# A change to a kernel

A Trainium2 kernel in raw Bass. Each change is traced through the code before it is run; then its result is given, and at the end why.

## The inputs

From the reference program:

~~~python
kernel_name = 'mk_vit_tower_postln_d2_tok_img1024_r4_203a34'
~~~

The reference program's inputs, by name, type and shape:

~~~text
x: float32 [4, 1, 512, 256]
L0_tok_w_qkv: float32 [768, 256]
L0_tok_b_qkv: float32 [768]
L0_tok_w_out: float32 [256, 256]
L0_tok_b_out: float32 [256]
L0_attn_wq: float32 [256, 256]
L0_attn_wk: float32 [256, 256]
L0_attn_wv: float32 [256, 256]
L0_attn_wg: float32 [256, 256]
L0_attn_wo: float32 [256, 256]
L0_ffn_router_weight: float32 [8, 256]
L0_ffn_router_bias: float32 [8]
L0_ffn_gate_up_proj: float32 [8, 256, 1024]
L0_ffn_gate_up_bias: float32 [8, 1024]
L0_ffn_down_proj: float32 [8, 512, 256]
L0_ffn_down_bias: float32 [8, 256]
L1_attn_Wq: float32 [256, 272]
L1_attn_bq: float32 [272]
L1_attn_Wk: float32 [256, 256]
L1_attn_bk: float32 [256]
L1_attn_Wv: float32 [256, 256]
L1_attn_bv: float32 [256]
L1_attn_Wo: float32 [256, 256]
L1_attn_bo: float32 [256]
L1_attn_qn_w: float32 [16]
L1_attn_kn_w: float32 [16]
L1_ffn_gate_w: float32 [8, 256]
L1_ffn_expert_bias: float32 [8]
L1_ffn_w_up: float32 [8, 352, 256]
L1_ffn_w_down: float32 [8, 256, 352]
L1_ffn_shared_w_up: float32 [352, 256]
L1_ffn_shared_w_down: float32 [256, 352]
~~~

## The kernel

This version passes the check below. Parts that the changes do not touch are left out, as marked.

~~~python
from contextlib import ExitStack
import numpy as np
import concourse.bass as bass
from concourse import mybir
F32 = mybir.dt.float32
BF16 = mybir.dt.bfloat16
I32 = mybir.dt.int32
U32 = mybir.dt.uint32
ALU = mybir.AluOpType
ACT = mybir.ActivationFunctionType
AX_X = mybir.AxisListType.X
P = 128
B = 4
S = 512
D = 256
H = 16
HD = D // H
KD = D // P
TT = S // P
NT = B * TT
HG = H // 4
Q_PART = (0, 0, 0, 1, 1, 2)
K_PART = (0, 1, 2, 0, 1, 0)
SK = HD * len(Q_PART)
E = 8
FI = 512
LIMIT = 7.0
HID = 352
HIDP = 384
# ... lines 30 to 36 stand in the diff
RMS_EPS = 1e-6
class Chain:
    def __init__(self, eng, sem):
        self.eng, self.sem, self.n = eng, sem, 0
    def mark(self, ins):
        ins.then_inc(self.sem, 1)
        self.n += 1
        return self.n
    def wait(self, n=None):
        self.eng.wait_ge(self.sem, self.n if n is None else n)
def semaphores(nc, ctx, prefix):
    taken = []
    def sem(name):
        taken.append(nc.alloc_semaphore(prefix + name))
        return taken[-1]
    def give_back():
        nc.clear_and_free_semaphores(taken)
        nc.all_engine_barrier()
    ctx.callback(give_back)
    return sem
def spread(ap, shape):
    return ap.broadcast_to(shape)
def attention_order(kind):
    softmax = kind != "ret"
    if kind == "tok":
        prepare = [(3, "qk", 0), (5, "qk", 2), (7, "qk", 1), (9, "qk", 3)]
    elif kind == "ret":
        prepare = [(0, "turn_h", 0), (0, "turn_h", 1)] + [(1 + t, "rows", t) for t in range(TT)]
        prepare += [(6 + i, "qk", f) for i, f in enumerate((0, 2, 1, 3))]
    else:
        prepare = [(t, "combine", t) for t in range(TT)] + [(4, "deviation_in", 0)]
        prepare += [(5 + t // 2, "normalise_in", t) for t in range(TT)] + [(7, "fetch", t) for t in range(TT)]
        prepare += [(7, "turn_h", 0), (7, "turn_h", 1)] + [(8 + t, "rows", t) for t in range(TT)]
        prepare += [(9 + t, "square", t) for t in range(TT)] + [(12, "root", 0)]
        prepare += [(13 + t // 2, "norm", t) for t in range(TT)]
        prepare += [(15 + i, "qk", f) for i, f in enumerate((0, 2, 1, 3))]
    prepare += [(h + 1, "split", f) for h, what, f in prepare if what == "qk"]
    prepare = sorted(prepare, key=lambda x: (x[0], x[1] != "split"))
    length = prepare[-1][0] + 1
    finish = [(2 + t, "turn_o", t) for t in range(TT)] + [(7 + k, "turn_back", k) for k in range(KD)]
    if kind == "rms":
        finish += [(8 + u, "add_bias", u) for u in range(2)]
# ... lines 79 to 83 left out
    lead = LEAD if softmax else 0
# ... lines 85 to 89 left out
    for u in range(-lead, B * H):
# ... lines 91 to 93 left out
        if softmax and u + lead < B * H:
# ... lines 95 to 107 left out
        fill += [(what, bb, i) for bb in range(ahead, B) for at, what, i in prepare if at == u - H * (bb - ahead)]
# ... lines 109 to 115 left out
    items += [("values", B - 1, TT * (HG - 1) + i) for i in range(TT)]
    items += [(what, B - 2, i) for at, what, i in finish if at >= H]
    items += [(what, B - 1, i) for _, what, i in finish]
    return items
def attention_weights(nc, kind, ctx, dram, sem):
# ... lines 121 to 126 left out
    w["first"] = [room("w_in", [P, KD, nw], dram[f"{kind}_w_in"].rearrange("(k p) n -> p k n", p=P))]
    w["rest"] = [room("w_o", [P, KD, D], dram[f"{kind}_w_o"].rearrange("(k p) n -> p k n", p=P))]
    if kind == "tok":
        w["first"].append(room("bias_qk", [P, 4], dram["tok_b_qk"]))
        w["rest"].append(room("bias_v", [P, D], dram["tok_b_v"].partition_broadcast(P)))
    if kind == "rms":
        w["first"] += [room("bias_in", [P, nw], dram["rms_b_in"].partition_broadcast(P)),
                       room("norm_w", [P, 2], dram["rms_norm_w"])]
    if kind == "ret":
        w["first"] += [room(x, [P, TT, 32 * 8], dram[x].rearrange("(t p) r -> p t r", p=P)) for x in ("cos", "sin")]
# ... lines 137 to 146 left out
def attention(nc, kind, env, dram):
    tok, ret, rmsn = kind == "tok", kind == "ret", kind == "rms"
    softmax = not ret
    htok, ident = env["htok"], env["ident"]
# ... lines 151 to 165 left out
    with ExitStack() as ctx:
        def sb(name, shape, dt=F32):
            return ctx.enter_context(nc.sbuf_tensor(f"{kind}_{name}", shape, dt))
        def ps(name, shape, dt=F32):
            return ctx.enter_context(nc.psum_tensor(f"{kind}_{name}", shape, dt))
        sem = semaphores(nc, ctx, f"{kind}_")
# ... lines 172 to 194 left out
        if not tok:
# ... lines 196 to 202 left out
            mv = sb("mv", [P, NT, 2])
            rstd = sb("rstd", [P, NT])
# ... lines 205 to 220 left out
        first_in = w["first_in"], 16 * len(w["first"])
        rest_in = w["rest_in"], 16 * len(w["rest"])
        x_in = [sem(f"x_in{i}") for i in range(2)]
        fetched = [sem(f"fetched{t}") for t in range(TT)] if rmsn else []
# ... lines 225 to 263 left out
        stats_ready = sem("stats_ready")
        normed = sem("normed")
# ... lines 266 to 290 left out
        def _(sp):
# ... lines 292 to 318 left out
            if ours:
                load_weights(sp, w, "first")
# ... lines 321 to 326 left out
            assert len(spare) <= B * H
            begun = set()
            late = []
            for what, b, i in order:
# ... lines 331 to 334 left out
                if what == "values_in" and tok and i == TT - 1 and b + 2 < B:
# ... lines 336 to 356 left out
        def _(pool):
# ... lines 358 to 364 left out
            for what, b, i in order:
                n = nth[what, b, i]
                if what == "fetch" and b + 1 < B:
                    if b >= 0:
                        pool.wait_ge(combined, TT * b + i + 1)
                    for k in range(2):
# ... lines 371 to 373 left out
                        ).then_inc(fetched[i], 16)
                if what == "deviation_in":
# ... lines 376 to 378 left out
                    chain.mark(pool.tensor_scalar(rstd_in[:, :], mv_in[:, :, 1], 1.0, LN_EPS, ALU.mult, ALU.add))
                    chain.wait()
                    pool.tensor_tensor(rstd_in[:, :], rstd_in[:, :], half[:, 0:TT], ALU.pow).then_inc(rstd_in_ready, 1)
                if what == "rows" and ret:
# ... lines 383 to 387 left out
                    chain.mark(pool.tensor_tensor(r[:, :, 0, :], a[:, :, 0, :], z[:, :, 1, :], ALU.subtract))
                    pool.tensor_tensor(r[:, :, 1, :], a[:, :, 1, :], z[:, :, 0, :], ALU.add).then_inc(rot_ready, 1)
                    chain.wait()
                    pool.wait_ge(rot_ready, n + 1)
                if what == "split":
                    pool.wait_ge(part1_ready, n + 1)
                    pool.tensor_tensor(parts[:, n % 2, 2, :], left[:, n % 2, :], parts[:, n % 2, 1, :],
                                       ALU.subtract).then_inc(parts_ready, 1)
                if what == "turn_max":
# ... lines 397 to 400 left out
                    chain.mark(pool.tensor_copy(mparts[:, 0, :], a))
                    chain.wait()
                    chain.mark(pool.tensor_tensor(r, a, mparts[:, 0, :], ALU.subtract))
                    chain.wait()
                    chain.mark(pool.tensor_copy(mparts[:, 1, :], r))
                    chain.wait()
                    pool.tensor_tensor(mparts[:, 2, :], r, mparts[:, 1, :], ALU.subtract).then_inc(mparts_ready, 1)
# ... lines 408 to 412 left out
                if what == "add_bias":
                    y = htok[:, TT * b + 2 * i:TT * b + 2 * i + 2, :]
# ... lines 415 to 419 left out
                if what == "deviation":
                    t = TT * b
                    pool.wait_ge(stats_ready, t + TT)
                    chain.mark(pool.tensor_scalar(rstd[:, t:t + TT], mv[:, t:t + TT, 1], 1.0, LN_EPS,
                                                  ALU.mult, ALU.add))
                    chain.wait()
                    pool.tensor_tensor(rstd[:, t:t + TT], rstd[:, t:t + TT], half[:, 0:TT],
                                       ALU.pow).then_inc(rstd_ready, 1)
        @block.tensor
        def _(pe):
# ... lines 430 to 440 left out
            def turn_h(b, k):
# ... lines 442 to 444 left out
                for t in range(TT):
                    mm = pe.transpose(dst[:, P * t:P * t + P], htok[:, TT * b + t, P * k:P * k + P], ident[:, :])
# ... lines 447 to 568 left out
            def turn_r(b, k):
                if k == 0:
                    pe.wait_ge(normed, TT * (b + 1))
                dst = use_out("turn_r", b, k)
                for t in range(TT):
                    mm = pe.transpose(dst[:, P * t:P * t + P], htok[:, TT * b + t, P * k:P * k + P], ident[:, :])
# ... lines 575 to 589 left out
        def _(act):
            act.wait_ge(*first_in)
            for what, b, i in order:
# ... lines 593 to 605 left out
                if what == "root":
# ... lines 607 to 610 left out
                    act.activation(rms[:, 0, :, :].rearrange("p t a -> p (t a)"),
                                   ssq[:, :, :].rearrange("p t a -> p (t a)"), ACT.Sqrt,
# ... lines 613 to 670 left out
        def _(dve):
# ... lines 672 to 674 left out
            for what, b, i in order:
                n = nth[what, b, i]
                if what == "combine":
                    dve.wait_ge(fetched[i], 16 * 2 * (b + 1))
                    y = htok[:, TT * b + i, :]
                    for k in range(2):
                        chain.mark(dve.scalar_tensor_tensor(out=y, in0=got[:, i, k, :],
                                                            scalar=back["weight"][:, TT * b + i, k:k + 1], in1=y,
                                                            op0=ALU.mult, op1=ALU.add))
                        chain.wait()
                    chain.mark(dve.bn_stats(stats[:, :], y))
                    chain.wait()
                    dve.bn_aggr(mv_in[:, i, :], stats[:, :]).then_inc(combined, 1)
                    dve.wait_ge(combined, n + 1)
                if what == "normalise_in":
                    dve.wait_ge(rstd_in_ready, b + 1)
                    y = htok[:, TT * b + i, :]
                    dve.tensor_scalar(y, y, mv_in[:, i, 0:1], rstd_in[:, i:i + 1], ALU.subtract,
                                      ALU.mult).then_inc(rows_in, 1)
                if what == "values_in" and n == 0:
                    dve.wait_ge(*rest_in)
                if what == "rows":
# ... lines 697 to 702 left out
                    else:
# ... lines 704 to 707 left out
                        dve.tensor_tensor(quad(xcos[:, :]), quad(src), both(cos[:, i, :]), ALU.mult)
                        dve.tensor_tensor(quad(xsin[:, :]), quad(src), both(sin[:, i, :]),
                                          ALU.mult).then_inc(rows_ready, 1)
# ... lines 711 to 716 left out
                if what == "norm":
                    if i == 0:
                        dve.wait_ge(roots_ready, b + 1)
                    chain.mark(dve.reciprocal(rms[:, 1, i, :], rms[:, 0, i, :]))
                    chain.wait()
                    r = spread(rms[:, 1, i, :].rearrange("p (a o) -> p a o", o=1), [P, 32, HD])
                    dve.tensor_tensor(heads(rot[:, i, :]), heads(rot[:, i, :]), r, ALU.mult).then_inc(rot_ready, 1)
                if what == "qk":
# ... lines 725 to 729 left out
                    if tok:
                        dve.scalar_tensor_tensor(out=left[:, n % 2, :], in0=src, scalar=bias_qk[:, i:i + 1], in1=part0,
                                                 op0=ALU.add, op1=ALU.subtract).then_inc(left_ready, 1)
                    elif rmsn:
                        dve.scalar_tensor_tensor(out=left[:, n % 2, :], in0=src, scalar=norm_w[:, i // 2:i // 2 + 1],
                                                 in1=part0, op0=ALU.mult, op1=ALU.subtract).then_inc(left_ready, 1)
                    else:
                        dve.tensor_tensor(left[:, n % 2, :], src, part0, ALU.subtract).then_inc(left_ready, 1)
# ... lines 738 to 744 left out
                if what == "turn_max":
# ... lines 746 to 749 left out
                    dve.tensor_scalar(negm[:, 0, :], src[0:H * TT // 2, 0:P], -1.0, None, ALU.mult).then_inc(negm_ready, 1)
# ... lines 751 to 762 left out
                if what == "scores" and ret and i % 2 == 0:
# ... lines 764 to 768 left out
                    dve.tensor_tensor(prob[:, hh % P_SLOTS, 0:S].rearrange("p (t n) -> p t n", n=P),
                                      score[:, 0, 0, :].rearrange("p (t n) -> p t n", n=P),
                                      spread(causal[:, :].rearrange("p (t n) -> p t n", t=1), [P, TT, P]),
                                      ALU.mult).then_inc(prob_diag, 1)
                if what == "turn_o":
# ... lines 774 to 777 left out
                    if ret:
                        dve.wait_ge(gate_ready, n + 1)
                        dve.tensor_tensor(heads(otok[:, i, :]), o[:, :, 0:HD], heads(gate[:, b % 2, i, :]),
                                          ALU.mult).then_inc(otok_ready, 1)
                        continue
                    r = rden[:, i, :]
                    if rmsn:
                        dve.wait_ge(gate_ready, n + 1)
                        chain.mark(dve.tensor_tensor(r, o[:, :, HD], gate[:, b % 2, i, :], ALU.mult))
                        chain.wait()
                        dve.reciprocal(r, r).then_inc(rden_step, 1)
                    else:
                        dve.reciprocal(r, o[:, :, HD]).then_inc(rden_step, 1)
                    dve.wait_ge(rden_step, n + 1)
                    dve.tensor_tensor(heads(otok[:, i, :]), o[:, :, 0:HD],
                                      spread(r.rearrange("p (h o) -> p h o", o=1), [P, H, HD]),
                                      ALU.mult).then_inc(otok_ready, 1)
                if what == "project_o":
                    dve.wait_ge(out_filled, out_at[what, b, i] + 1)
                    t = TT * b + 2 * i
                    y = htok[:, t:t + 2, :]
# ... lines 799 to 806 left out
                if what == "stats":
                    dve.wait_ge(y_ready, 2 * b + i // 2 + 1)
                    chain.mark(dve.bn_stats(stats[:, :], htok[:, TT * b + i, :]))
                    chain.wait()
                    dve.bn_aggr(mv[:, TT * b + i, :], stats[:, :]).then_inc(stats_ready, 1)
                    dve.wait_ge(stats_ready, n + 1)
                if what == "layernorm":
                    t = TT * b + i
                    dve.wait_ge(rstd_ready, b + 1)
                    dve.tensor_scalar(htok[:, t, :], htok[:, t, :], mv[:, t, 0:1], rstd[:, t:t + 1],
                                      ALU.subtract, ALU.mult).then_inc(normed, 1)
# ... lines 818 to 821 left out
def moe(nc, layer, env, dram):
    first = layer == 0
    htok, ident = env["htok"], env["ident"]
    rows_in, rows_out = dram[f"slots{layer}"], dram[f"results{layer}"]
    XT = F32 if first else BF16
    with ExitStack() as outer:
        def sbo(name, shape, dt=F32):
            return outer.enter_context(nc.sbuf_tensor(f"m{layer}_{name}", shape, dt))
# ... lines 830 to 832 left out
        if first:
# ... lines 834 to 841 left out
        with ExitStack() as ctx:
            def sb(name, shape, dt=F32):
                return ctx.enter_context(nc.sbuf_tensor(f"r{layer}_{name}", shape, dt))
            def ps(name, shape, dt=F32):
                return ctx.enter_context(nc.psum_tensor(f"r{layer}_{name}", shape, dt))
# ... lines 847 to 854 left out
            choice = sb("choice", [P, NT, E]) if not first else score
# ... lines 856 to 875 left out
            places = ps("places", [P, S])
            counts = ps("counts", [P, S])[:, 0:E]
            sofar = sb("sofar", [P, 2, NT, E])
            if first:
# ... lines 880 to 923 left out
            def _(sp):
                if first:
# ... lines 926 to 929 left out
                if not first:
# ... lines 931 to 935 left out
                        src = dram["m1_w_up" if up else "m1_w_dn"][e].rearrange("(k p) n -> p k n", p=P)
                        sp.dma_start(raw[:, i % 2, 0:n].rearrange("p (k n) -> p k n", k=KD if up else HC),
                                     src).then_inc(raw_in[i % 2], 16)
                else:
                    for dst, src in down:
                        sp.dma_start(dst, src).then_inc(down_in, 16)
                    sp.wait_ge(weights_in, 16 * len(late))
            @block.tensor
            def _(pe):
                def turn(b):
                    for k in range(KD):
                        u = KD * b + k
                        if u >= 2:
                            pe.wait_ge(ht_ready, u - 1)
                        for t in range(TT):
                            mm = pe.transpose(turned[:, u % 2, P * t:P * t + P], htok[:, TT * b + t, P * k:P * k + P],
                                              ident[:, :])
                        mm.then_inc(turned_filled, 1)
                def shared_up(b):
                    pe.wait_ge(ht_ready, KD * (b + 1))
                    if b == 0:
                        pe.wait_ge(weights_in, 16 * len(late))
                    for c in range(HC):
                        u = HC * b + c
                        if u >= 2:
                            pe.wait_ge(relu_ready, u - 1)
                        for k in range(KD):
                            mm = pe.matmul(shup[:, u % 2, :], s_up[:, k, P * c:P * c + P],
                                           hT[:, k, S * b:S * b + S], start=(k == 0), stop=(k == KD - 1))
                        mm.then_inc(up_filled, 1)
                def shared_down(b):
                    pe.wait_ge(hid_ready, HC * (b + 1))
                    for i in range(2):
                        u = 2 * b + i
                        if u >= 2:
                            pe.wait_ge(dn_read, u - 1)
                        for t in range(2):
                            for c in range(HC):
                                mm = pe.matmul(shdn[:, u % 2, D * t:D * t + D],
                                               hid[:, b % 2, c, P * (2 * i + t):P * (2 * i + t) + P],
                                               s_dn[:, c, :], start=(c == 0), stop=(c == HC - 1))
# ... lines 977 to 983 stand in the diff
                pe.wait_ge(ones_set, 1)
                flat = lambda a: a.rearrange("p n e -> p (n e)")
                pe.matmul(places[:, 0:NT * E], before[:, :], flat(both[:, :, :]), start=True, stop=False)
                pe.wait_ge(sofar_ready, 1)
# ... lines 988 to 993 stand in the diff
                        if n >= 2:
                            pe.wait_ge(bcast_read, n - 1)
                        pe.matmul(bcast[:, n % 2, 0:width], spread(ident[0:E, e:e + 1], [E, P]),
                                  brows[:, at:at + width], start=True, stop=True).then_inc(bcast_filled, 1)
                if not first:
                    for b in range(B):
                        if b + 1 < B:
                            shared_up(b + 1)
                        if b + 2 < B:
                            turn(b + 2)
                        shared_down(b)
            @block.scalar
            def _(act):
                if first:
                    act.wait_ge(logits_ready, 1)
                act.activation(score[:, :, :].rearrange("p n e -> p (n e)"),
                               logit[:, :, :].rearrange("p n e -> p (n e)"),
                               ACT.Exp if first else ACT.Sigmoid).then_inc(exp_ready, 1)
                if first:
                    for n, (e, at, width) in enumerate(spans):
                        dst = b_gu[:, e, at:at + width] if at < 2 * FI else b_dn[:, e, :]
                        act.wait_ge(bcast_filled, n + 1)
                        act.activation(dst, bcast[:, n % 2, 0:width], ACT.Copy).then_inc(bcast_read, 1)
                if not first:
                    def take(u):
                        act.wait_ge(turned_filled, u + 1)
                        b, k = u // KD, u % KD
                        act.activation(hT[:, k, S * b:S * b + S], turned[:, u % 2, :], ACT.Copy).then_inc(ht_ready, 1)
                    def cast(i):
                        e, up = i // 2, i % 2 == 0
                        n = KD * HIDP if up else HC * D
                        act.wait_ge(raw_in[i % 2], 16 * (i // 2 + 1))
                        dst = (w_up if up else w_dn)[:, e, :, :].rearrange("p k n -> p (k n)")
                        act.activation(dst, raw[:, i % 2, 0:n], ACT.Copy).then_inc(cast_done, 1)
                    def relu(b):
                        for c in range(HC):
                            act.wait_ge(up_filled, HC * b + c + 1)
                            if b >= 2 and c == 0:
# ... lines 1032 to 1044 stand in the diff
            def _(pool):
                pool.memset(ones[:, :], 1.0).then_inc(ones_set, 1)
                pool.wait_ge(slots_ready, 1)
                pool.wait_ge(*env["slots_cleared"][layer])
                for n in range(NT):
                    if not first:
                        pool.wait_ge(scaled_ready, n + 1)
                    for k in range(2):
                        src = htok[:, n, :] if first else scaled[:, n, k, :]
                        pool.indirect_dma_start(rows_in, bass.IndirectOffsetOnAxis(ap=slot[:, n, k:k + 1], axis=0),
                                                src, None).then_inc(sent, 16)
                pool.wait_ge(sent, 16 * 2 * NT)
            @block.vector
            def _(dve):
                chain = Chain(dve, dve_step)
                def then(ins):
                    chain.mark(ins)
                    chain.wait()
                def over_tiles(ap):
                    return spread(ap.rearrange("p (n e) -> p n e", n=1), [P, NT, E])
                def over_experts(ap, n=NT):
                    return spread(ap.rearrange("p (n e) -> p n e", e=1), [P, n, E])
                dve.wait_ge(*env["tables_in"])
                if first:
                    then(dve.tensor_tensor(logit[:, :, :], logit[:, :, :], over_tiles(rb[:, :]), ALU.add))
                    then(dve.tensor_reduce(top[:, :], logit[:, :, :], AX_X, ALU.max))
                    dve.tensor_tensor(logit[:, :, :], logit[:, :, :], over_experts(top[:, :]),
                                      ALU.subtract).then_inc(logits_ready, 1)
                    dve.wait_ge(exp_ready, 1)
                    then(dve.tensor_reduce(total[:, :], score[:, :, :], AX_X, ALU.add))
                    then(dve.reciprocal(total[:, :], total[:, :]))
                    then(dve.tensor_tensor(score[:, :, :], score[:, :, :], over_experts(total[:, :]), ALU.mult))
                else:
                    dve.wait_ge(exp_ready, 1)
                    then(dve.tensor_tensor(choice[:, :, :], score[:, :, :], over_tiles(rb[:, :]), ALU.add))
                for n in range(NT):
                    chain.mark(dve.max(max8[:, n, :], choice[:, n, :]))
                chain.wait()
                for n in range(NT):
                    chain.mark(dve.max_index(idx8[:, n, :], max8[:, n, :], choice[:, n, :]))
                chain.wait()
                for k in range(2):
                    chain.mark(dve.tensor_copy(idxf[:, k, :], idx8[:, :, k]))
                chain.wait()
                for k in range(2):
                    chain.mark(dve.tensor_tensor(pick[:, k, :, :], over_tiles(iota[:, 0:E]),
                                                 over_experts(idxf[:, k, :]), ALU.is_equal))
                chain.wait()
# ... lines 1093 to 1103 left out
                for k in range(2):
                    chain.mark(dve.tensor_tensor(prod[:, k, :, :], pick[:, k, :, :], score[:, :, :], ALU.mult))
                chain.wait()
                for k in range(2):
                    chain.mark(dve.tensor_reduce(weight[:, :, k], prod[:, k, :, :], AX_X, ALU.add))
                chain.wait()
# ... lines 1110 to 1113 left out
                then(dve.tensor_tensor(tri[:, :, :], upto[:, :, :],
                                       spread(tiles[:, :].rearrange("p (a b) -> p a b", a=1), [P, E, E]), ALU.mult))
                then(dve.tensor_reduce(upto_e[:, :], tri[:, :, :], AX_X, ALU.add))
                then(dve.tensor_tensor(base[:, :], upto_e[:, :], tiles[:, :], ALU.subtract))
                then(dve.tensor_scalar(base[:, :], base[:, :], float(P), None, ALU.mult))
                then(dve.tensor_tensor(place[:, :, :], places[:, 0:NT * E].rearrange("p (n e) -> p n e", e=E),
                                       over_tiles(base[:, :]), ALU.add))
                for k in range(2):
                    chain.mark(dve.tensor_tensor(prod[:, k, :, :], pick[:, k, :, :], place[:, :, :], ALU.mult))
                chain.wait()
                for k in range(2):
                    chain.mark(dve.tensor_reduce(slotf[:, k, :], prod[:, k, :, :], AX_X, ALU.add))
                chain.wait()
                dve.tensor_copy(slot[:, :, :].rearrange("p n k -> p k n"), slotf[:, :, :]).then_inc(slots_ready, 1)
                if not first:
                    def square(b):
                        for u in range(HC * b, HC * b + HC):
                            dve.wait_ge(relu_ready, u + 1)
                            x = hid[:, b % 2, u % HC, :]
                            dve.tensor_tensor(x, x, x, ALU.mult).then_inc(hid_ready, 1)
                    def scale(n):
                        dve.tensor_scalar(scaled[:, n, 0, :], htok[:, n, :], weight[:, n, 0:1], None, ALU.mult)
                        dve.tensor_scalar(scaled[:, n, 1, :], htok[:, n, :], weight[:, n, 1:2], None,
                                          ALU.mult).then_inc(scaled_ready, 1)
                    def join(u):
                        dve.wait_ge(dn_filled, u + 1)
                        y = htok[:, 2 * u:2 * u + 2, :]
# ... lines 1141 to 1146 left out
                                       spread(upto_e[:, :].rearrange("p (n e) -> p n e", n=1), [P, NI, E]),
                                       over_experts(iota[:, :], NI), ALU.is_le))
                then(dve.tensor_reduce(expf[:, :], cmp[:, :, :], AX_X, ALU.add))
                then(dve.tensor_scalar(expf[:, :], expf[:, :], float(E - 1), None, ALU.min))
                then(dve.tensor_copy(expert[:, :], expf[:, :]))
                if not first:
                    def every4(k):
                        return expf[:, k // 4 * 4:NI - 4 + k // 4 * 4].rearrange("p (i o) -> p i o", o=4)[:, :, k % 4]
                    then(dve.tensor_copy(packf[:, 0, :], every4(0)))
                    for k in range(1, 6):
                        dst = packf[:, k % 2, :] if k < 5 else packed[:, :]
                        then(dve.scalar_tensor_tensor(out=dst, in0=every4(k), scalar=float(E ** k),
                                                      in1=packf[:, 1 - k % 2, :], op0=ALU.mult, op1=ALU.add))
                if not first:
                    for b in range(B):
                        if b + 1 < B:
                            square(b + 1)
                            for n in range(TT * (b + 1), TT * (b + 2)):
                                scale(n)
                        dve.wait_ge(scaled_ready, TT * (b + 1))
                        dve.wait_ge(turned_filled, KD * (b + 1))
                        join(2 * b)
                        join(2 * b + 1)
        with ExitStack() as ctx:
            def sb(name, shape, dt=F32):
                return ctx.enter_context(nc.sbuf_tensor(f"t{layer}_{name}", shape, dt))
            def ps(name, shape, dt=F32):
                return ctx.enter_context(nc.psum_tensor(f"t{layer}_{name}", shape, dt))
            sem = semaphores(nc, ctx, f"t{layer}_")
            (tiles_first if first else tiles_second)(nc, env, sb, ps, sem, ctx, dict(
                rows_in=rows_in, rows_out=rows_out, expert=expert, packed=packed, w_dn=w_dn,
                **(dict(w_gu=w_gu, b_gu=b_gu, b_dn=b_dn, down_in=(down_in, 16 * E)) if first else dict(w_up=w_up))))
        if first:
            return
        with ExitStack() as ctx:
            def sb(name, shape, dt=F32):
                return ctx.enter_context(nc.sbuf_tensor(f"c{layer}_{name}", shape, dt))
            sem = semaphores(nc, ctx, f"c{layer}_")
            got = sb("got", [P, NT, 2, D], BF16)
            stats = sb("stats", [P, 6])
            mv = sb("mv", [P, NT, 2])
# ... lines 1188 to 1195 stand in the diff
            root_ready = sem("root_ready")
            normed = sem("normed")
            stored = sem("stored")
            block = ctx.enter_context(nc.Block())
            @block.gpsimd
            def _(pool):
                pool.memset(eps[:, :], LN_EPS).then_inc(eps_set, 1)
                for n in range(NT):
# ... lines 1204 to 1230 stand in the diff
                        chain.wait()
                    chain.mark(dve.bn_stats(stats[:, :], y))
# ... lines 1233 to 1240 stand in the diff
                for n in range(0, NT, 2):
                    sp.wait_ge(normed, n + 2)
                    sp.dma_start(out[:, n:n + 2, :], htok[:, n:n + 2, :]).then_inc(stored, 16)
                sp.wait_ge(stored, 16 * (NT // 2))
def in_steps(eng, first, last, step, unroll=2):
    turns = (last - first) // unroll
    if turns > 1:
        with eng.Fori(0, turns) as i:
            for d in range(unroll):
                step(i * unroll + (first + d), (first + d) % unroll)
    else:
        turns = 0
    for j in range(first + unroll * turns, last):
        step(j, j % unroll)
def tiles_first(nc, env, sb, ps, sem, ctx, t):
    ident, expert = env["ident"], t["expert"]
    KF = FI // P
    xin = sb("xin", [P, 2, D])
    xT = sb("xT", [P, 2, KD, P])
    g = sb("g", [P, 2, FI])
    u = sb("u", [P, 2, FI])
    sig = sb("sig", [P, 2, FI])
    act_t = sb("act", [P, 2, FI])
    aT = sb("aT", [P, 2, KF, P])
    y = sb("y", [P, 2, D])
    x_ps = ps("x_ps", [P, 2 * KD, P])
    g_ps = ps("g_ps", [P, 2, FI])
    u_ps = ps("u_ps", [P, 2, FI])
    a_ps = ps("a_ps", [P, KF, P])
    y_ps = ps("y_ps", [P, 2 * D])
    x_in = [sem(f"x_in{i}") for i in range(2)]
    x_turned = sem("x_turned")
    xT_ready = sem("xT_ready")
    g_filled = sem("g_filled")
    u_filled = sem("u_filled")
    g_ready = sem("g_ready")
    u_ready = sem("u_ready")
    g_min = sem("g_min")
    u_clip = sem("u_clip")
    sig_ready = sem("sig_ready")
    glu_ready = sem("glu_ready")
# ... lines 1282 to 1305 left out
    def _(pe):
        def turn_x(j, q, early=False):
            pe.wait_ge(x_in[q], 8 * (j - q) + 16)
            if not early:
# ... lines 1310 to 1313 left out
        def gate(j, q, early=False):
            e = of_expert(pe, j)
            pe.wait_ge(xT_ready, j + 1)
            if not early:
# ... lines 1318 to 1324 left out
        def up(j, q, e, early=False):
            if not early:
# ... lines 1327 to 1332 left out
        def turn_a(j, q, early=False):
            pe.wait_ge(a_ready, j + 1)
            if not early:
# ... lines 1336 to 1339 left out
        def down(j, q, early=False):
            e = of_expert(pe, j)
            pe.wait_ge(aT_ready, j + 1)
            if not early:
# ... lines 1344 to 1371 left out
        last = NU - 2
        e = gate(last + 1, 1 - last % 2)
        down(last - 2, last % 2)
        up(last + 1, 1 - last % 2, e)
        turn_a(last - 1, 1 - last % 2)
        down(last - 1, 1 - last % 2)
        turn_a(last, last % 2)
        down(last, last % 2)
        turn_a(last + 1, 1 - last % 2)
        down(last + 1, 1 - last % 2)
    @block.scalar
    def _(act):
# ... lines 1384 to 1410 left out
        last = NU - 1
        take_a(last - 2, last % 2)
        sigmoid(last, last % 2)
        save(last - 4, last % 2)
        take_a(last - 1, 1 - last % 2)
        save(last - 3, 1 - last % 2)
        take_a(last, last % 2)
        for j in range(last - 2, NU):
            save(j, j % 2)
    @block.gpsimd
    def _(pool):
        def step(j, q):
            pool.wait_ge(sig_ready, j + 1)
            pool.tensor_tensor(sig[:, q, :], sig[:, q, :], g[:, q, :], ALU.mult).then_inc(glu_ready, 1)
        in_steps(pool, 0, NU, step)
    @block.vector
    def _(dve):
        def hidden(j, q, early=False):
# ... lines 1429 to 1443 left out
            if not early:
                dve.wait_ge(a_turned, j - 1)
            dve.scalar_tensor_tensor(out=act_t[:, q, :], in0=u[:, q, :], scalar=1.0, in1=sig[:, q, :],
                                     op0=ALU.add, op1=ALU.mult).then_inc(a_ready, 1)
        def result(j, q, early=False):
            e = of_expert(dve, j)
            dve.wait_ge(y_filled, j + 1)
            if not early:
# ... lines 1452 to 1467 left out
def tiles_second(nc, env, sb, ps, sem, ctx, t):
    packed, ident = t["packed"], env["ident_bf"]
    HC = HIDP // P
    DEEP = 4
    xin = sb("xin", [P, DEEP, D], BF16)
# ... lines 1473 to 1475 left out
    y = sb("y", [P, DEEP, D], BF16)
# ... lines 1477 to 1479 left out
    x_in = [sem(f"x_in{i}") for i in range(DEEP)]
# ... lines 1481 to 1487 left out
    y_saved = [sem(f"y_saved{i}") for i in range(DEEP)]
    block = ctx.enter_context(nc.Block())
    @block.sync
    def _(sp):
        def rows(ap, j):
            return ap[bass.ds(j * P, P), :]
        def load(j, q):
            sp.dma_start(xin[:, q, :], rows(t["rows_in"], j)).then_inc(x_in[q], 16)
        def step(j, q):
            sp.wait_ge(x_turned, j - DEEP + 1)
            load(j, q)
        for j in range(DEEP):
            load(j, j)
        in_steps(sp, DEEP, NU, step, DEEP)
        for q, s in enumerate(y_saved):
            sp.wait_ge(s, 16 * len(range(q, NU, DEEP)))
    @block.tensor
    def _(pe):
        def turn_x(j, q, early=False):
            pe.wait_ge(x_in[q], 16 // DEEP * (j - q) + 16)
            if not early:
                pe.wait_ge(xT_ready, j - 1)
            for k in range(KD):
                mm = pe.transpose(x_ps[q % 2][:, P * k:P * k + P], xin[:, q, P * k:P * k + P], ident[:, :])
            mm.then_inc(x_turned, 1)
        def of_experts(i):
            word = pe.value_load(packed[0:1, bass.ds(i, 1)], min_val=0, max_val=E ** 6 - 1)
            return [(word // E ** k) % E for k in range(6)]
        def up(j, q, e, early=False):
            pe.wait_ge(xT_ready, j + 1)
            if not early:
                pe.wait_ge(h_ready, j - 1)
            for c in range(HC):
                for k in range(KD):
                    mm = pe.matmul(h_ps[q % 2][:, P * c:P * c + P],
                                   t["w_up"][:, bass.ds(e, 1), k, P * c:P * c + P].rearrange("p o n -> p (o n)"),
                                   xT[:, q % 2, k, :], start=(k == 0), stop=(k == KD - 1))
            mm.then_inc(h_filled, 1)
        def down(j, q, e, early=False):
            pe.wait_ge(hsq_ready, j + 1)
            if not early:
                pe.wait_ge(y_ready, j - 1)
            for c in range(HC):
                mm = pe.matmul(y_ps[q % 2][:, 0:D], hsq[:, q % 2, c, :],
# ... lines 1532 to 1540 stand in the diff
                down(j - 1, d, e[d], early and d < 2)
        turn_x(0, 0, True)
        turn_x(1, 1, True)
        e = of_experts(0)
# ... lines 1545 to 1554 stand in the diff
            if j + 2 < NU:
                turn_x(j + 2, (j + 2) % DEEP)
            if j + 1 < NU:
                up(j + 1, (j + 1) % DEEP, e[j + 1 - done])
            down(j - 1, (j - 1) % DEEP, e[j - 1 - done])
    @block.scalar
    def _(act):
        def take_x(j, q):
            act.wait_ge(x_turned, j + 1)
            act.activation(xT[:, q % 2, :, :], x_ps[q % 2][:, 0:D].rearrange("p (k n) -> p k n", k=KD), ACT.Copy).then_inc(xT_ready, 1)
        def relu(j, q, early=False):
            act.wait_ge(h_filled, j + 1)
            if not early:
                act.wait_ge(hsq_ready, j - 1)
            act.activation(h[:, q % 2, :, :].rearrange("p c n -> p (c n)"), h_ps[q % 2][:, 0:HIDP],
                           ACT.Relu).then_inc(h_ready, 1)
        def save(j, q):
            act.wait_ge(y_ready, j + 1)
            act.dma_start(t["rows_out"][bass.ds(j * P, P), :], y[:, q, :]).then_inc(y_saved[q], 16)
        def step(j, q):
            take_x(j, q)
            relu(j - 1, (q - 1) % DEEP)
            save(j - 4, q)
        take_x(0, 0)
        take_x(1, 1)
        relu(0, 0, True)
        take_x(2, 2)
        relu(1, 1, True)
        take_x(3, 3)
        relu(2, 2)
        in_steps(act, 4, NU, step, DEEP)
        relu(NU - 1, (NU - 1) % DEEP)
        for j in range(NU - 4, NU):
            save(j, j % DEEP)
    @block.vector
    def _(dve):
        def square(j, q, early=False):
            dve.wait_ge(h_ready, j + 1)
            if not early:
                dve.wait_ge(y_filled, j - 1)
            x = h[:, q % 2, :, :]
            dve.tensor_tensor(hsq[:, q % 2, :, :], x, x, ALU.mult).then_inc(hsq_ready, 1)
        def result(j, q, early=False):
            dve.wait_ge(y_filled, j + 1)
            if not early:
                dve.wait_ge(y_saved[q], 16 // DEEP * (j - q))
            dve.tensor_copy(y[:, q, :], y_ps[q % 2][:, 0:D]).then_inc(y_ready, 1)
        def step(j, q):
            square(j, q)
            result(j - 2, (q - 2) % DEEP)
        for j in range(DEEP + 2):
            square(j, j % DEEP, j < 2)
            if j >= 2:
                result(j - 2, j - 2, True)
        in_steps(dve, DEEP + 2, NU, step, DEEP)
        for j in (NU - 2, NU - 1):
            result(j, j % DEEP)
# ... lines 1612 to 1619 left out
def vit_tower(nc, dram):
    with ExitStack() as ctx:
        htok = ctx.enter_context(nc.sbuf_tensor("htok", [P, NT, D], F32))
        ident = ctx.enter_context(nc.sbuf_tensor("ident", [P, P], F32))
# ... lines 1624 to 1637 left out
        tables_in = ctx.enter_context(nc.semaphore("tables_in"))
# ... lines 1639 to 1641 left out
        env = dict(htok=htok, logits=logits, ident=ident, ident_bf=ident_bf, tables_in=(tables_in, 16 * len(loads)),
                   slots_cleared=[(s, 16 * n) for s, n in zip(cleared, clears)], slot=slot, weight=weight,
                   experts_rows=dict(rows=dram["results0"], slot=slot, weight=weight), **tables)
        with ExitStack() as early:
            zeros = early.enter_context(nc.sbuf_tensor("zeros", [P, ZCOLS], F32))
            env["ret_weights"] = attention_weights(
                nc, "ret", early, dram, lambda name: ctx.enter_context(nc.semaphore(f"ret_{name}")))
            later = [(dst, src, tables_in) for dst, src in loads]
            w = env["ret_weights"]
            later += [(dst, src, w[f"{which}_in"]) for which in ("first", "rest") for dst, src in w[which]]
            for layer, zero in enumerate((zeros[:, :], zeros[:, :].bitcast(BF16))):
                flat = dram[f"slots{layer}"].rearrange("(p r) d -> p (r d)", p=P)
                per = ZCOLS * (layer + 1)
                later += [(flat[:, c * per:(c + 1) * per], zero, cleared[layer]) for c in range(clears[layer])]
            env["tok_spare"] = later
# ... lines 1657 to 1670 left out
def kernel(**inputs):
# ... lines 1672 to 1683 left out
    arrays = {
        "x": I["x"].reshape(B * S, D).T,
# ... lines 1686 to 1719 left out
    dram = {k[3:]: nc.dram_tensor(k, a.shape, _mybir.dt.from_np(a.dtype), kind="ExternalInput").ap()
            for k, a in arrays.items()}
    dram["out"] = nc.dram_tensor("out_0", (B * S, D), F32, kind="ExternalOutput").ap()
    dram["scratch"] = nc.dram_tensor("scratch", (B, 2, SK, H, S), BF16, kind="Internal").ap()
    for layer, dt in ((0, F32), (1, BF16)):
        dram[f"slots{layer}"] = nc.dram_tensor(f"slots{layer}", (NS * P, D), dt, kind="Internal").ap()
        dram[f"results{layer}"] = nc.dram_tensor(f"results{layer}", (NU * P, D), dt, kind="Internal").ap()
    vit_tower(nc, dram)
    r = _run(nc, [arrays], core_ids=[0])
    return r.results[0]["out_0"].reshape(B, S, D)
~~~

## The check

Each version is built for the chip and then run in the instruction-level simulator with its race detector on. The run must end, and the outputs must be finite and agree with the reference within bounds. A version can fail by a data race, a semaphore race, a deadlock, NaN or inf, wrong values, a read of memory that it has not written, or a refusal by the build. The simulator fills memory that was never written with NaN and refuses most reads of bytes that still belong to an earlier tile.

## Change 1, to the kernel above

~~~diff
--- before.py
+++ after.py
@@ -30,7 +30,7 @@
 NU = (2 * B * S + E * (P - 1)) // P
 NS = NU + NU % 2
 NI = 4 * -(-NU // 4) + 4
-LEAD = 10
+LEAD = 9
 ZCOLS = 1024
 PROJECTED = {"tok": 3 * D, "ret": 4 * D, "rms": 3 * D + H}
 LN_EPS = 1e-5
@@ -977,7 +977,6 @@
                         mm.then_inc(dn_filled, 1)
                 if not first:
                     turn(0)
-                    shared_up(0)
                     turn(1)
                 pe.wait_ge(*env["tables_in"])
                 pe.wait_ge(both_ready, 1)
@@ -988,6 +987,8 @@
                 pe.matmul(places[:, 0:NT * E], ones[:, :], flat(sofar[:, 1, :, :]), start=False, stop=True)
                 pe.matmul(counts, ones[:, :], sofar[:, 1, NT - 1, :], start=True, stop=False)
                 pe.matmul(counts, ones[:, :], both[:, NT - 1, :], start=False, stop=True).then_inc(places_filled, 1)
+                if not first:
+                    shared_up(0)
                 if first:
                     pe.wait_ge(biases_in, 16 * len(biases))
                     for n, (e, at, width) in enumerate(spans):
@@ -1032,13 +1033,13 @@
                                 act.wait_ge(dn_filled, 2 * (b - 1))
                             act.activation(hid[:, b % 2, c, :], shup[:, (HC * b + c) % 2, :],
                                            ACT.Relu).then_inc(relu_ready, 1)
-                    take(0)
-                    take(1)
+                    for u in range(2 * KD):
+                        take(u)
                     for b in range(B):
                         relu(b)
-                        if b + 1 < B:
-                            take(2 * b + 2)
-                            take(2 * b + 3)
+                        if b + 2 < B:
+                            take(KD * (b + 2))
+                            take(KD * (b + 2) + 1)
                         for i in range(4 * b, 4 * b + 4):
                             cast(i)
             @block.gpsimd
@@ -1188,8 +1189,7 @@
             root = sb("root", [P, NT])
             rstd = sb("rstd", [P, NT])
             eps = sb("eps", [P, 1])
-            GRP = 1
-            fetched = [sem(f"fetched{i}") for i in range(NT // GRP)]
+            fetched = [sem(f"fetched{n}") for n in range(NT)]
             eps_set = sem("eps_set")
             dve_step = sem("dve_step")
             stats_ready = sem("stats_ready")
@@ -1204,27 +1204,19 @@
                     for k in range(2):
                         pool.indirect_dma_start(got[:, n, k, :], None, rows_out,
                                                 bass.IndirectOffsetOnAxis(ap=slot[:, n, k:k + 1], axis=0)
-                                                ).then_inc(fetched[n // GRP], 16)
+                                                ).then_inc(fetched[n], 16)
             @block.scalar
             def _(act):
                 act.wait_ge(eps_set, 1)
-                for g in range(NT // GRP):
-                    act.wait_ge(stats_ready, GRP * (g + 1))
-                    act.activation(root[:, GRP * g:GRP * g + GRP], mv[:, GRP * g:GRP * g + GRP, 1], ACT.Sqrt,
+                for n in range(NT):
+                    act.wait_ge(stats_ready, n + 1)
+                    act.activation(root[:, n:n + 1], mv[:, n, 1:2], ACT.Sqrt,
                                    bias=eps[:, 0:1]).then_inc(root_ready, 1)
             @block.vector
             def _(dve):
                 chain = Chain(dve, dve_step)
-                def normalise(g):
-                    dve.wait_ge(root_ready, g + 1)
-                    chain.mark(dve.reciprocal(rstd[:, GRP * g:GRP * g + GRP], root[:, GRP * g:GRP * g + GRP]))
-                    chain.wait()
-                    for n in range(GRP * g, GRP * g + GRP):
-                        dve.tensor_scalar(htok[:, n, :], htok[:, n, :], mv[:, n, 0:1], rstd[:, n:n + 1],
-                                          ALU.subtract, ALU.mult).then_inc(normed, 1)
-                for n in range(NT):
-                    if n % GRP == 0:
-                        dve.wait_ge(fetched[n // GRP], 16 * 2 * GRP)
+                def combine(n):
+                    dve.wait_ge(fetched[n], 16 * 2)
                     y = htok[:, n, :]
                     for k in range(2):
                         chain.mark(dve.tensor_tensor(y, y, got[:, n, k, :], ALU.add))
@@ -1233,8 +1225,17 @@
                     chain.wait()
                     dve.bn_aggr(mv[:, n, :], stats[:, :]).then_inc(stats_ready, 1)
                     dve.wait_ge(stats_ready, n + 1)
-                    if n % GRP == GRP - 1:
-                        normalise(n // GRP)
+                def normalise(n):
+                    dve.wait_ge(root_ready, n + 1)
+                    chain.mark(dve.reciprocal(rstd[:, n:n + 1], root[:, n:n + 1]))
+                    chain.wait()
+                    dve.tensor_scalar(htok[:, n, :], htok[:, n, :], mv[:, n, 0:1], rstd[:, n:n + 1],
+                                      ALU.subtract, ALU.mult).then_inc(normed, 1)
+                for n in range(NT + 1):
+                    if n < NT:
+                        combine(n)
+                    if n:
+                        normalise(n - 1)
             @block.sync
             def _(sp):
                 out = dram["out"].rearrange("(t p) d -> p t d", p=P)
@@ -1532,9 +1533,8 @@
                                t["w_dn"][:, bass.ds(e, 1), c, :].rearrange("p o n -> p (o n)"),
                                start=(c == 0), stop=(c == HC - 1))
             mm.then_inc(y_filled, 1)
-        def four_steps(i, early=False):
-            e = of_experts(i)
-            for d in range(DEEP):
+        def steps(i, e, places, early=False):
+            for d in places:
                 j = i * DEEP + (d + 1)
                 turn_x(j + 2, (d + 3) % DEEP)
                 up(j + 1, (d + 2) % DEEP, e[d + 2])
@@ -1545,10 +1545,15 @@
         up(0, 0, e[0], True)
         turn_x(2, 2)
         up(1, 1, e[1], True)
-        four_steps(0, True)
+        steps(0, e, range(DEEP), True)
         last = (NU - 2 - DEEP) // DEEP
-        with pe.Fori(1, last + 1) as i:
-            four_steps(i)
+        assert last % 2 == 0
+        with pe.Fori(0, last // 2) as i:
+            e = of_experts(i * 2 + 1)
+            steps(i * 2 + 1, e, range(DEEP - 1))
+            later = of_experts(i * 2 + 2)
+            steps(i * 2 + 1, e, [DEEP - 1])
+            steps(i * 2 + 2, later, range(DEEP))
         e = of_experts(last + 1)
         done = DEEP * (last + 1)
         for j in range(done + 1, NU + 1):
~~~

### Trace

1. Hunks in the diff's order.
- `LEAD` 10 → 9: scheduling lead of the softmax attentions.
- moe PE: `shared_up(0)` leaves its place between `turn(0)` and `turn(1)`. It touches `shup`, `ht_ready`, `relu_ready`, `up_filled`.
- moe PE: `shared_up(0)` returns after the `counts` matmuls, under `if not first`.
- moe ACT: four takes first, then after `relu(b)` the takes of block b+2 instead of b+1. It touches `turned`, `hT`, `turned_filled`, `ht_ready`.
- Final combine: `fetched` is one semaphore per tile, with `GRP` gone.
- Final combine ACT and DVE: per-tile root, and `normalise(n - 1)` after `combine(n)`. It touches `mv`, `root`, `rstd`, `htok`.
- tiles_second PE: `steps(i, e, places)` replaces `four_steps`.
- tiles_second PE: `Fori` over pairs of groups, with an assert, and `later` loaded before the last step of the odd group.

2. LEAD. `lead = LEAD if softmax else 0` drives `for u in range(-lead, B * H)`. For "tok" the prepare list runs to step 10 (the split at 9 + 1), so its length is 11. The lines that set `ahead` and place the fills, and the score and probability slots, are left out. What the lead of 9 does to their waits cannot be traced; this stays open and no fault is claimed from it.

3. moe layer 1, constants. KD = 256 / 128 = 2. HIDP = 384, so three 128-wide chunks; HC in moe is set on an unseen line, but `n = KD * HIDP if up else HC * D` and `s_up[:, k, P * c:P * c + P]` fit the 3 that tiles_second computes as `HIDP // P`. `turned` and `shup` are indexed `u % 2`, two slots each.

4. PE opening, after the change. `turn(0)`: u = 0, 1 without waits, so `turned_filled` reaches 2. `turn(1)`: u = 2 needs `ht_ready` ≥ 1 and u = 3 needs ≥ 2. ACT supplies both: sigmoid first, then take(0) and take(1), which wait for `turned_filled` 1 and 2. Does the sigmoid need something from PE? For layer 1 `if first: act.wait_ge(logits_ready, 1)` is skipped. So `turned_filled` reaches 4 and take(2), take(3) bring `ht_ready` to 4.

5. Routing matmuls. PE waits for `both_ready` and `sofar_ready`, which DVE produces after `exp_ready` from the sigmoid. DVE waits on no relu before those in the printed lines, since `square` comes after the routing chain. The `places` and `counts` groups are closed before `shared_up(0)`. This part proceeds.

6. `shared_up(0)`: `ht_ready` ≥ 2 holds. u = 0, 1 are free; u = 2 waits `relu_ready` ≥ 1. ACT has finished its four takes and is in `relu(0)`, whose c = 0 waits `up_filled` ≥ 1. That is met, so `relu_ready` goes 1, 2, 3 and `up_filled` is 3. No cycle here.

7. Next on ACT. After `relu(0)` with b = 0, `if b + 2 < B` is 2 < 4, so `take(KD * 2)` = take(4) runs, opening with `act.wait_ge(turned_filled, u + 1)`, that is ≥ 5. Who raises `turned_filled` to 5? Only `mm.then_inc(turned_filled, 1)` in `turn(2)`, k = 0, since turns 0 and 1 gave 4.

8. Next on PE. The unchanged loop at b = 0 reads `shared_up(b + 1)`, then `turn(b + 2)`, then `shared_down(b)`. So `shared_up(1)` precedes `turn(2)`. Its waits:
- `ht_ready` ≥ 4: met.
- u = 3: `relu_ready` ≥ 2, met.
- u = 4: `relu_ready` ≥ 3, met.
- u = 5: `relu_ready` ≥ 4.
The fourth increment belongs to `relu(1)`, c = 0. In ACT's order that stands behind take(4), take(5) and the casts of b = 0.

9. Can either side slip past? PE at u = 5 needs relu 4; ACT reaches it only after `turned_filled` ≥ 5; PE raises that only in `turn(2)`, after u = 5. Each engine's waits are met in its own program order, and the Trainium skill describes ScalarE's queue as strict FIFO. TensorE's reordering only pulls weight loads ahead; the matmuls stay in program order, so `turn(2)` cannot overtake. No other engine writes `relu_ready` or `turned_filled` in the printed lines. The cycle closes on every schedule.

10. Did the old order have it? ACT went `relu(0)`, take(2), take(3), needing `turned_filled` 3 and 4, and PE issued `turn(1)` before `shared_up(1)`. Then `relu(1)` c = 0 waited `up_filled` ≥ 4, given by u = 3, and released u = 5. take(4) came only after `relu(1)`. So the altered take distance introduces the cycle. It would not arise if HC were 2 or less, but 384 columns of hidden rule that out.

11. Final combine. Each `fetched[n]` gets two DMAs, 32 in all, and `combine(n)` waits for 32, the full count. ACT reads `mv[:, n, 1:2]` after `stats_ready` ≥ n + 1 while DVE may write `mv[:, n + 1, :]`, other bytes. `normalise(n - 1)` waits `root_ready` ≥ n, and the `chain.wait()` covers `rstd`. Stores wait `normed` ≥ n + 2, raised in tile order. Sound.

12. tiles_second. NU = (4096 + 1016) // 128 = 39. `last` = (39 − 2 − 4) // 4 = 8, even, so the assert holds. `Fori(0, 4)` covers groups 1–2, 3–4, 5–6, 7–8, as before. Step d = 3 uses e[5] and e[3] of the odd group; `later` starts the even group. The tail uses `of_experts(9)`; NI = 44 and `every4` yields 10 words, so index 9 is inside. Two lists of six expert values are live together; register allotment is not visible, a small build risk only.

13. Ranking. The cycle in steps 7–9 is certain on printed lines and stops layer 1's moe before its first `shared_down`. The LEAD effect and register use stay unproven. The forecast is that PE waits for `relu_ready` ≥ 4 and ACT for `turned_filled` ≥ 5 for ever.

Verdict before the run: it deadlocks (chance of passing: 4 in 100).

### Result

The version deadlocked.

~~~text
DeadlockException: Deadlock detected!
simulate(): machine quiescent with 63 timeline(s) still parked — deadlock:
  core 0 I-11737: parked on SemWait { wait: SyncWait { sync_type: semaphore, id: 122, ant_name: Some("r1_cast_done"), wait_mode: sem_ge_imm, wait_value: Some(1), wait_reg: None }, receive_overhead_ns: 0 }
  core 0 I-11809: parked on SemWait { wait: SyncWait { sync_type: semaphore, id: 124, ant_name: Some("r1_relu_ready"), wait_mode: sem_ge_imm, wait_value: Some(4), wait_reg: None }, receive_overhead_ns: 29 }
  core 0 I-11927: parked on SemWait { wait: SyncWait { sync_type: semaphore, id: 110, ant_name: Some("r1_turned_filled"), wait_mode: sem_ge_imm, wait_value: Some(5), wait_reg: None }, receive_overhead_ns: 8 }
~~~

## Trying a fix

Steps 7 to 9 found it: `r1_turned_filled` 5 is ACT's wait in take(4), `r1_relu_ready` 4 PE's in `shared_up(1)`; `r1_cast_done` 1 likely follows, since `cast(0)` stands behind take(4). PE must issue `turn(b + 2)` first, which keeps the new take distance.

~~~diff
--- before.py
+++ after.py
@@ -999,8 +999,8 @@
                 if not first:
                     for b in range(B):
+                        if b + 2 < B:
+                            turn(b + 2)
                         if b + 1 < B:
                             shared_up(b + 1)
-                        if b + 2 < B:
-                            turn(b + 2)
                         shared_down(b)
             @block.scalar
~~~

`turn(2)` needs `ht_ready` 3 and 4, already given by the four takes; `turn(3)` needs 5 and 6, given after `relu(0)`. `relu(2)` and `relu(3)` still find `dn_filled` 2 and 4 before their blocks' `shared_up` finishes. Both `turned` slots stay guarded by `ht_ready`. No count or space changes. What remains is whatever the stop hid: the values under the lead of 9, the paired loop and the final combine. A pass is likely. Chance of passing: 88 in 100.

The patched version passed the check.

The pass confirms the cycle's cure in the simulator, though the patched version was not run on a chip. The patch adds no wait and keeps the longer take distance: `turn(b + 2)` needs no higher `ht_ready` than the `shared_up(b + 1)` behind it. "PE must issue" is too strong: `relu(1)` stands behind take(4) and take(5), so the fifth and sixth `turned_filled` need only come before the wait of u = 5, and likewise the seventh and eighth before that of u = 8. `cast_done` was rightly marked likely. `LEAD` was not tested alone.

## Why change 1 failed

The rule comes from the code: an engine cannot pass its own unmet wait. The Trainium skill adds that ScalarE is strict FIFO and that matmuls keep program order, so a chip would hang too (not run). Before the change, ACT reached `relu(1)` after taking blocks 0 and 1 alone, whose turns PE issues before `shared_up(1)`.

The trace in hindsight. The forecast was right, and steps 7 to 9 decided it. Recounted: NU = 39, `last` = 8, NI = 44 with 10 packed words, and 32 per `fetched[n]` all hold. Step 3 took three chunks in moe from tiles_second, the defining line being left out; the wait value in the message fits it. Step 2 left the effect of `LEAD` open, since its lines are left out, and step 12 left register allotment open. The patched version keeps both edits, so the pass settles them for this build and simulator, not for a chip.

To carry over. When one engine's work is moved a block ahead in a software pipeline, list both engines' program order for the first blocks and check that the increment each wait needs does not stand behind the partner's own blocked wait. Count buffer-reuse waits per chunk: here the third chunk of a two-slot buffer closed the cycle.
